# A change to a kernel

A Trainium2 kernel in raw Bass. Each change is traced through the code before it is run; then its result is given, and at the end why.

## The inputs

From the reference program:

~~~python
kernel_name = 'mk_early_fusion_d2_tok_img1024_r4_3d11f0'
~~~

The reference program's inputs, by name, type and shape:

~~~text
x: float32 [16, 3, 128, 128]
txt: float32 [16, 77, 256]
L0_tok_Wp: float32 [256, 768]
L0_tok_b: float32 [256]
L0_attn_Wq: float32 [256, 512]
L0_attn_Wkv: float32 [256, 1024]
L0_attn_Wo: float32 [512, 256]
L0_ffn_w_gate: float32 [256, 8]
L0_ffn_w_gate_up: float32 [8, 256, 2048]
L0_ffn_w_down: float32 [8, 1024, 256]
L1_attn_wq: float32 [256, 256]
L1_attn_wk: float32 [256, 256]
L1_attn_wv: float32 [256, 256]
L1_attn_wo_w: float32 [256, 256]
L1_attn_wo_b: float32 [256]
L1_ffn_attn_mask: bool [1024, 1024]
L1_ffn_Wg: float32 [256, 16]
L1_ffn_Wq: float32 [16, 256, 64]
L1_ffn_bq: float32 [16, 64]
L1_ffn_Wkv: float32 [16, 256, 128]
L1_ffn_bkv: float32 [16, 128]
L1_ffn_Wo: float32 [16, 64, 256]
L1_ffn_bo: float32 [256]
L1_ffn_ln_g: float32 [256]
L1_ffn_ln_b: float32 [256]
~~~

## The kernel

This version passes the check below. Parts that the changes do not touch are left out, as marked.

~~~python
import concourse.bass as bass
from concourse import mybir
from contextlib import ExitStack
IMAGES = 16
PATCHES = 64
TEXT = 77
SEQ = PATCHES + TEXT
D = 256
P = 128
KC = D // P
TILES = -(-IMAGES * SEQ // P)
ROWS = TILES * P
# ... lines 13 to 23 left out
EXPERTS = 8
F = 1024
FK = F // P
# ... lines 27 to 37 left out
EXPW = KC * 2 * F + FK * D
# ... lines 39 to 42 left out
C_REGION, C_FIRST, C_UPTO = 478, 486, 494
# ... lines 44 to 57 left out
def load_expert(nc, S, place, w_gu, w_down, e):
    nc.gpsimd.dma_start(place[:, 0:KC * 2 * F], w_gu[e, :, :]).then_inc(S("wexp_ld"), 16)
    nc.gpsimd.dma_start(place[:, KC * 2 * F:EXPW], w_down[e, :, :]).then_inc(S("wexp_ld"), 16)
def fusion_kernel(nc, patches, txt, pos_table, row_vectors, w_tok, w_qkv0, w_o0, w_gate, w_gu, w_down,
# ... lines 62 to 65 left out
    with ctx:
# ... lines 67 to 84 left out
        psum = ctx.enter_context(nc.psum_tensor("psum", [P, 8, 512], f32))
# ... lines 86 to 94 left out
        region = const[:, C_REGION:C_REGION + EXPERTS]
# ... lines 96 to 108 left out
        wexp = sb("wexp", [P, 2 * EXPW])
# ... lines 110 to 115 left out
        pad_tab = sb("pad_tab", [1, EXPERTS], i32)
# ... lines 117 to 119 left out
        def f32r(x):
            return x.bitcast(mybir.dt.float32r)
        sems = {}
        def S(name):
            if name not in sems:
                sems[name] = ctx.enter_context(nc.semaphore(name))
            return sems[name]
# ... lines 127 to 199 left out
        wraw = view(big, 0, EXPW)
        wraw0 = view(wexp, 0, EXPW)
        whigh = over("w_high", "wexp", 0, 2 * EXPW)
        wlow = over("w_low", "big", EXPW, 2 * EXPW)
# ... lines 204 to 257 left out
        qf = view(wexp, 3200, SEQ)
        kf = view(wexp, 3341, SEQ)
        vf = view(wexp, 10500, 2, SEQ)
        ef = view(wexp, 3623, SEQ)
        af = view(wexp, 3764, 2, SEQ)
        mf = view(wexp, 4046, 2)
        rf = view(wexp, 4048, 2)
        aofm = view(wexp, 4052, 2, 2, D)
        aofr = view(wexp, 5076, 2, 2, D)
        o1 = view(big, 0, GT, D)
        aofl = view(big, 2 * TILES * D, TILES, D)
        ys_slot, gates = tok[:, :, 0:2].bitcast(i32), tok[:, :, 2:4]
        AHEAD = 2
        LASTB = SEQ - (TILES - 1) * GB
        def by_position(rows_d, width):
            return bass.AP(rows_d.tensor, 0, [[width, POS], [SEQ * width, IMAGES], [1, width]])
        A1_CHUNKS = ((0, 2), (2, 6), (6, 12), (12, 18))
        def image_columns(x, c, lo, hi, b):
            return x.rearrange("p c (n i) -> p c n i", i=IMAGES)[:, c, lo:hi, ds(b, 1)].rearrange("p n o -> p (n o)")
        def image_rows(rows_d, lo, hi, b):
            return rows_d.rearrange("(n i) c -> n i c", i=IMAGES)[lo:hi, ds(b, 1), :]
        ROWS_X2, ROWS_X1, ROWS_A1 = (TILES * n for n in range(3))
        PRODUCT_O1 = TILES
        ROOT_3, ROOT_4, ROOT_5 = GROUPS, GROUPS + TILES // 2, GROUPS + TILES
        YG_FROM = 32 * (TILES // RING)
        TOTALS, PROBS_T, CHOICES = 1, 2, 3
        W0_HIGH, EXP_GATES, EXP_HEADS = 1, 2, 3
# ... lines 285 to 290 stand in the diff
            "moe_tok_ready",
            "v1_ones",
            "lg3_ready",
            "pr3_ready",
            "oT_ready"))}
        def images_of(t):
            return min(((t + 1) * P - 1) // SEQ, IMAGES - 1) + 1
        LASTB0 = IMAGES - 1
        assert TILES == IMAGES + 2 and all(images_of(t) <= t + 1 for t in range(TILES - 2)) and images_of(TILES - 3) < IMAGES
        block = ctx.enter_context(nc.Block())
        @block.sync
        def _(sp):
            sp.dma_start(wtok_sb, w_tok).then_inc(S("pt_ld0"), 16)
            for n in range(IMAGES // 4):
                sp.dma_start(pt_places[n].rearrange("p o k n -> p o (k n)"), patches[2 * n:2 * n + 2, :, :, :].rearrange("o p k n -> p o (k n)")).then_inc(S(f"pt_ld{n}"), 16)
                if n == 0:
                    sp.dma_start(posb, pos_table).then_inc(S("tables_ld"), 16)
                    sp.dma_start(rowv[:, 0, :], row_vectors[:, 0, :]).then_inc(S("tables_ld"), 16)
            def load_group(g, tiles):
                for s in range(2):
                    sp.wait_ge(S(f"tok_st{s}"), 32 * ((tiles + 1 - s) // 2))
                sp.dma_start(h[:, g * GT:(g + 1) * GT, :], h0_d[g * GT * P:(g + 1) * GT * P, :].rearrange("(t p) d -> p t d", p=P)).then_inc(S(f"h_ld{g}"), 16)
            for t in range(IMAGES // 2):
                sp.wait_ge(S("tok_ready"), t + 1)
                for r in range(2):
                    sp.dma_start(h0_img[2 * t + r, 0:PATCHES, :], h0s[64 * r:64 * r + 64, t % 2, :]).then_inc(S(f"tok_st{t % 2}"), 16)
                if t == 3:
                    sp.wait_ge(S("h0_st"), 16)
                    load_group(0, 3)
                    sp.dma_start(rowv[:, 1:5, :], row_vectors[:, 1:5, :]).then_inc(S("h_ld0"), 16)
                if t == 6:
                    sp.wait_ge(S("h0_st"), 48)
                    load_group(1, 6)
            load_group(2, IMAGES // 2)
            sp.dma_start(wo_sb[:, :, :], w_o0).then_inc(S("weights_ld"), 16)
            sp.dma_start(wgate_sb[:, :, :], w_gate).then_inc(S("weights_ld"), 16)
            sp.dma_start(wrout_sb[:, :, :], w_router).then_inc(S("weights_ld"), 16)
            sp.dma_start(aof_d[SEQ * HF:POS * HF, :], zeros[0:(POS - SEQ) * HF, :]).then_inc(S("zero_st"), 16)
            with sp.Fori(0, TILES // 2) as i:
                for s in range(2):
                    t = 2 * i + s
                    sp.wait_ge(S("v0_ready"), t + 2)
                    sp.dma_start(v0_d[ds(t * P, P), :], vst[:, s, :]).then_inc(S(f"v0_st{s}"), 16)
            for s in range(2):
                sp.wait_ge(S(f"v0_st{s}"), 16 * (TILES // 2 + 1))
            sp.wait_ge(S("qkv_ps"), TILES)
            sp.dma_start(wqkv1_sb, w_qkv1).then_inc(S("weights_ld"), 16)
            sp.dma_start(wo1_sb, w_o1).then_inc(S("weights_ld"), 16)
            sp.wait_ge(S("qkT_ready"), 2 * TILES + 2)
            for b in range(IMAGES):
                s = b % 2
                if b >= 2:
# ... lines 343 to 355 stand in the diff
                sp.wait_ge(S("xsT_ps"), j + 1)
                sp.dma_start(xsl[:, s, :], xs_d[ds(row, P), :]).then_inc(S(f"xsl_ld{s}"), 16)
                if j == 4:
                    sp.wait_ge(S("dve_did"), DID["moe_tok_ready"])
                    sp.dma_start(tok_d.rearrange("(t p) c -> p t c", p=P), tok[:, :, :]).then_inc(S("h2_st"), 16)
                if 4 <= j < 4 + GROUPS:
                    rows = slice((j - 4) * GT, (j - 3) * GT)
                    sp.dma_start(h2_d.rearrange("(t p) d -> p t d", p=P)[:, rows, :], h[:, rows, :]).then_inc(S("h2_st"), 16)
                if j == 10:
                    sp.wait_ge(S("h2_st"), 16 * (GROUPS + 1))
                if 10 <= j < 10 + TILES:
                    t = j - 10
                    sp.dma_start(h[:, t, :], by_position(h2_d, D)[t * GB:(t + 1) * GB, :, :]).then_inc(S("h2_ld"), 16)
                    sp.dma_start(tok[:, t, :], by_position(tok_d, 4)[t * GB:(t + 1) * GB, :, :]).then_inc(S("h2_ld"), 16)
            with sp.Fori(0, TILES // 2) as i:
                for s in range(2):
                    t = 2 * i + s
                    sp.wait_ge(S("qkr_ready"), t + 1)
                    sp.dma_start(rp[:, s, :, :], rope[:, ds(t, 1), :, :].rearrange("p o k n -> p (o k) n")).then_inc(S(f"rp_ld{s}"), 16)
            for s in range(2):
                sp.wait_ge(S(f"v1_st{s}"), 16 * (TILES // 2 + 1))
            sp.wait_ge(S("pool_did"), VRAW_ZERO)
            with sp.Fori(0, IMAGES // 2) as i:
                for s in range(2):
                    b = 2 * i + s
                    sp.wait_ge(S("pv1_ps"), b + 1)
                    sp.dma_start(v1m[:, s, :, :], image_rows(v1_d, 0, P, b).rearrange("n o (h v) -> n (o h) v", h=H1)).then_inc(S(f"v1_ld{s}"), 16)
# ... lines 383 to 403 left out
            sp.wait_ge(S("zero_st"), 16 * (EXPERTS + 1))
            for r in range(2):
                sp.sem_inc(S(f"aofl_ld{r}"), 16)
            with sp.Fori(0, GROUPS) as g:
                for r in range(2):
                    sp.wait_ge(S(f"aofl_ld{r}"), 16 * (g + 1))
                    sp.dma_start(aofl[:, ds(g * GT + r * HT, HT), :],
                                 aof_d[ds((g * GT + r * HT) * P, HT * P), :].rearrange("(n p) d -> p n d", p=P)).then_inc(S(f"aofl_ld{r}"), 16)
            for t in range(TILES):
                sp.wait_ge(S("out_ready"), t + 1)
                if t < TILES - 1:
                    sp.dma_start(out.rearrange("s b d -> b s d")[t * GB:(t + 1) * GB, :, :], o1[:, t % GT, :]).then_inc(S(f"out_st{t % GT}"), 16)
                else:
                    sp.dma_start(out.rearrange("s b d -> b s d")[SEQ - LASTB:SEQ, :, :], o1[0:LASTB * IMAGES, t % GT, :]).then_inc(S(f"out_st{t % GT}"), 16)
            for n in range(GT):
                sp.wait_ge(S(f"out_st{n}"), 16 * GROUPS)
        @block.gpsimd
        def _(pool):
            nc.gpsimd.memset(zeros[:, :], 0.0).then_inc(S("pool_did"), 1)
            nc.gpsimd.memset(ones[:, :], 1.0).then_inc(S("pool_did"), 1)
            nc.gpsimd.memset(minus16[:, :], -16.0).then_inc(S("pool_did"), 1)
            nc.gpsimd.memset(eps[:, :], 1e-5).then_inc(S("pool_did"), 1)
            def scatter(t):
                pool.wait_ge(S("slot_ready"), t + 1)
                for k in range(2):
                    nc.gpsimd.indirect_dma_start(xs_d, bass.IndirectOffsetOnAxis(slot[:, t, k:k + 1], 0), xn2(t), None).then_inc(S(f"xs_st{t % RING}"), 16)
# ... lines 430 to 436 stand in the diff
                pool.wait_ge(S(f"xsl_ld{s}"), 16)
            load_expert(nc, S, wraw, w_gu, w_down, 1)
            pool.wait_ge(S("wexp_ready"), 1)
            pool.wait_ge(S("dve_did"), DID["tables_ready"])
            for e in range(1, EXPERTS):
                at = ((e + 1) % 2) * EXPW
                pool.wait_ge(S("wexp_ld"), 32 * e + 48)
                if e >= 2:
                    done = pool.value_load(end_tab[0:1, e - 2:e - 1], min_val=2, max_val=2 * SLOT_TILES + 2)
                    pool.wait_ge(S("dn_ps"), done)
                    pool.sem_inc(S("passed"), 1)
                nc.gpsimd.tensor_copy(f32r(whigh[:, at:at + EXPW]), wraw).then_inc(S("split"), 1)
                pool.wait_ge(S("split"), e + 3)
                nc.gpsimd.tensor_tensor(f32r(wlow[:, at:at + EXPW]), wraw, whigh[:, at:at + EXPW], ALU.subtract).then_inc(S("wexp_ready"), 1)
                if e + 1 < EXPERTS:
                    pool.wait_ge(S("wexp_ready"), e + 1)
                    load_expert(nc, S, wraw, w_gu, w_down, e + 1)
            pool.wait_ge(S("h2_ld"), 32 * TILES)
            for s in range(2):
                pool.wait_ge(S(f"ys_st{s}"), 16 * ((SLOT_TILES + 1 - s) // 2 + 1))
            for t in range(TILES):
                if t >= RING:
                    pool.wait_ge(S("combined"), t - RING + 1)
                for k in range(2):
                    nc.gpsimd.indirect_dma_start(yg[:, k, t, :], None, ys_d, bass.IndirectOffsetOnAxis(ys_slot[:, t, k:k + 1], 0)).then_inc(S(f"xs_st{t % RING}"), 16)
            pool.wait_ge(S("dve_did"), DID["v1_ones"])
# ... lines 463 to 497 left out
        def _(act):
# ... lines 499 to 552 left out
            def exp0(b):
# ... lines 554 to 556 left out
                act.wait_ge(S("s0_ps"), 2 * b + 1)
                nc.scalar.activation(view(pm[:, s, Q0:Q0 + S0], 0, 2, 3 * SEQ), psum[:, 2:4, 0:3 * SEQ], ACT.Exp,
                                     bias=minus16[:, :], scale=16.0).then_inc(S("p0_ready"), 1)
                act.wait_ge(S("s0_ps"), 2 * b + 2)
                nc.scalar.activation(view(pm[:, s, 0:Q0], 0, 2, 2 * SEQ), psum[:, 0:2, 0:2 * SEQ], ACT.Exp,
                                     bias=minus16[:, :], scale=16.0).then_inc(S("p0_ready"), 1)
# ... lines 563 to 567 left out
            def first_reciprocal(b):
                s = b % 2
                act.wait_ge(S("sum0_ready"), b + 1)
                nc.scalar.activation(r0[:, s, :, :], vs[:, s, :, 1, :], ACT.Ln).then_inc(S("log_ready"), 1)
                act.wait_ge(S("log_ready"), logs.next())
                nc.scalar.activation(r0[:, s, :, :], r0[:, s, :, :], ACT.Exp, scale=-1.0).then_inc(S("r0_ready"), 1)
            def root2(t):
                act.wait_ge(S("var2_ready"), t + 2)
                nc.scalar.activation(rstd[:, t:t + 2], mv[:, t:t + 2, 1], ACT.Ln, bias=eps[:, :]).then_inc(S("log_ready"), 1)
                act.wait_ge(S("log_ready"), logs.next())
                nc.scalar.activation(rstd[:, t:t + 2], rstd[:, t:t + 2], ACT.Exp, scale=-0.5).then_inc(S("root2_ready"), 2)
            def keep_x2T(t, bank):
                act.wait_ge(S("rowsT_ps"), ROWS_X2 + t + 2)
                if t >= 2:
                    act.wait_ge(S("gate_ps"), t)
                nc.scalar.activation(xT[:, :, :, :], psum[:, bank, :].rearrange("p (t k n) -> p t k n", t=2, k=KC), ACT.Copy).then_inc(S("rowsT_ready"), 2)
            def split_first(n):
                act.wait_ge(S("wexp_ld"), 16 * 3)
                w = slice(2048 * n, 2048 * n + 2048)
                nc.scalar.activation(f32r(whigh[:, EXPW:][:, w]), wraw0[:, w], ACT.Copy).then_inc(S("split"), 1)
            logs = Count()
            nc.scalar.preload_act_table_set("natural_log_exp_and_others")
            exp0(0)
            for b in range(IMAGES):
                if b + 1 < IMAGES:
                    exp0(b + 1)
                if b >= 3 and b % 2:
                    root2(b - 3)
# ... lines 596 to 608 stand in the diff
            act.sem_inc(S("sil_ready"), 2)
            act.sem_inc(S("rowsT_ready"), 2)
            act.sem_inc(S("y_ready"), 2)
            for s in range(2):
                act.sem_inc(S(f"ys_st{s}"), 16)
            def keep_xsT(j, s):
                act.wait_ge(S("xsT_ps"), j + 3)
                nc.scalar.activation(f32r(xTh[:, s, :, :]), psum[:, 6, 0:D].rearrange("p (k n) -> p k n", k=KC), ACT.Copy).then_inc(S("xsT_ready"), 1)
            def silu(n, s):
                act.wait_ge(S("gu_ps"), n + 1)
                act.wait_ge(S("hid_ready"), n + 1)
                nc.scalar.activation(sil[:, s, :], psum[:, 2 * s, :], ACT.Silu).then_inc(S("sil_ready"), 1)
            def keep_y(j, s, i):
                act.wait_ge(S("dn_ps"), 2 * j + 4)
                act.wait_ge(S(f"ys_st{s}"), 16 * (i + 1))
                nc.scalar.activation(yst[:, s, :], psum[:, 7, 0:D], ACT.Copy).then_inc(S("y_ready"), 1)
                act.wait_ge(S("y_ready"), j + 3)
                act.dma_start(ys_d[ds(j * P, P), :], yst[:, s, :]).then_inc(S(f"ys_st{s}"), 16)
            keep_xsT(0, 0)
            keep_xsT(1, 1)
            silu(0, 0)
            silu(1, 1)
            for j in range(SLOT_TILES):
                if j + 1 < SLOT_TILES:
                    silu(2 * j + 2, 0)
                if j + 2 < SLOT_TILES:
                    keep_xsT(j + 2, j % 2)
# ... lines 636 to 656 left out
            def qkv1_step(t):
# ... lines 658 to 662 left out
                act.wait_ge(S("dve_did"), DID["v1_ones"])
# ... lines 664 to 759 left out
            def keep_x3T(t):
                s = t % 2
                act.wait_ge(S("xT_ps"), TILES + t + 1)
                if t >= 2:
                    act.wait_ge(S("gate_ps"), TILES + t - 1)
# ... lines 765 to 775 left out
            act.wait_ge(S("dve_did"), DID["lg3_ready"])
# ... lines 777 to 817 left out
        def _(dve):
            c = Count()
            def step(ins):
                ins.then_inc(S("dve_step"), 1)
                dve.wait_ge(S("dve_step"), c.next())
# ... lines 823 to 830 left out
            def normed(out_, t):
                return nc.vector.tensor_scalar(out_, h[:, t, :], mv[:, t, 0:1], rstd[:, ds(t, 1)], ALU.subtract, ALU.mult)
# ... lines 833 to 853 left out
            step(nc.vector.tensor_tensor(f32r(w0low), wqkv_sb, w0high, ALU.subtract))
            dve.sem_inc(S("dve_did"), 1)
            dve.sem_inc(S("qkn_ready"), 2)
            dve.sem_inc(S("xTl_ready"), 2)
            def low_x0T(t, s):
                dve.wait_ge(S("xT_ready"), t + 3)
                nc.vector.tensor_tensor(f32r(x0Tl[:, s, :, :]), psum[:, 5, 0:D].rearrange("p (k n) -> p k n", k=KC), xTh[:, s, :, :],
                                        ALU.subtract).then_inc(S("xTl_ready"), 1)
# ... lines 862 to 900 left out
            def bank_done(o0, gate=-1, rank=-1):
                dve.wait_ge(S("product_ps"), o0 + 1)
                if gate >= 0:
                    dve.wait_ge(S("gate_ps"), gate + 1)
                if rank >= 0:
                    dve.wait_ge(S("rank_ps"), rank + 1)
            def add_residual2(t, bank):
                step(nc.vector.tensor_tensor(h[:, t, :], psum[:, bank, 0:D], h[:, t, :], ALU.add))
            def keep_logits(t, n, bank, at=D):
                return nc.vector.tensor_copy(lg[:, t:t + n, :], psum[:, bank, at:at + n * EXPERTS].rearrange("p (t e) -> p t e", t=n))
            def place_rank(n, bank, at=D + 16):
                return nc.vector.tensor_tensor(place8[:, 0:n, :], psum[:, bank, at:at + n * EXPERTS].rearrange("p (t e) -> p t e", t=n),
                                               region.unsqueeze(1).to_broadcast([P, n, EXPERTS]), ALU.add)
# ... lines 914 to 919 left out
            def norm2(t):
                dve.wait_ge(S("root2_ready"), t + 2)
                dve.wait_ge(S("var2_ready"), t + 2)
                v, r = mv[:, t:t + 2, 1], rstd[:, t:t + 2]
                step(nc.vector.scalar_tensor_tensor(out=newton[:, 0, :], in0=v, scalar=1e-5, in1=r, op0=ALU.add, op1=ALU.mult))
                step(nc.vector.scalar_tensor_tensor(out=newton[:, 1, :], in0=newton[:, 0, :], scalar=-0.5, in1=r, op0=ALU.mult, op1=ALU.mult))
                step(nc.vector.scalar_tensor_tensor(out=r, in0=newton[:, 1, :], scalar=1.5, in1=r, op0=ALU.add, op1=ALU.mult))
                for x in (t, t + 1):
                    if x >= RING:
                        dve.wait_ge(S(f"xs_st{x % RING}"), 32 * (x // RING))
                    normed(xn2(x), x).then_inc(S("xn2_ready"), 1)
            def choose(t, n=2):
                rows, shape = slice(t, t + n), [P, n, EXPERTS]
                f_, l_ = first_of[:, 0:n, :], lead[:, 0:n]
                for k in range(2):
                    step(nc.vector.tensor_reduce(top2[:, rows, k], lg[:, rows, :], X, ALU.max))
                    step(nc.vector.tensor_tensor(f_, lg[:, rows, :], top2[:, rows, k:k + 1].to_broadcast(shape), ALU.is_equal))
                    step(nc.vector.tensor_tensor(f_, f_, lowest_first.unsqueeze(1).to_broadcast(shape), ALU.mult))
                    step(nc.vector.tensor_reduce(l_, f_, X, ALU.max))
                    step(nc.vector.tensor_tensor(oh[:, rows, k, :], f_, l_.unsqueeze(2).to_broadcast(shape), ALU.is_equal))
                    if k == 0:
                        step(nc.vector.scalar_tensor_tensor(out=lg[:, rows, :], in0=oh[:, rows, 0, :], scalar=-3e38, in1=lg[:, rows, :], op0=ALU.mult, op1=ALU.add))
                step(nc.vector.tensor_tensor(mask[:, rows, :], oh[:, rows, 0, :], oh[:, rows, 1, :], ALU.add))
                for x in range(t, t + n):
                    step(nc.vector.tensor_tensor(cum[:, x + 1, :], cum[:, x, :], mask[:, x, :], ALU.add))
                dve.sem_inc(S("mask_ready"), n)
            def give_slots(t, n=2):
                rows = slice(t, t + n)
                step(nc.vector.tensor_tensor(at8[:, 0:n, :, :], oh[:, rows, :, :], place8[:, 0:n, :].unsqueeze(2).to_broadcast([P, n, 2, EXPERTS]), ALU.mult))
                step(nc.vector.tensor_reduce(slotf[:, rows, :], at8[:, 0:n, :, :], X, ALU.add))
                step(nc.vector.tensor_copy(slot[:, rows, :], slotf[:, rows, :]))
                dve.sem_inc(S("slot_ready"), n)
            dve.wait_ge(S("qkv_ps"), TILES)
            step(nc.vector.memset(cum[:, 0, :], 0.0))
            for b in range(IMAGES):
                even = b % 2 == 0
                if b >= 2:
                    bank_done(b - 2, b - 3 if even else b - 4, b - 5 if even else b - 6)
                    add_residual2(b - 2, 0)
                    if even and b >= 4:
                        m = keep_logits(b - 4, 2, 0)
                        if b >= 6:
                            m = place_rank(2, 0)
                        step(m)
                    dve.sem_inc(S("bank_read"), 1)
                    stats2(b - 2)
                if b >= 1:
# ... lines 967 to 973 stand in the diff
                if b >= 4 and even:
# ... lines 975 to 1016 stand in the diff
            step(nc.vector.tensor_scalar(lastj, endf[:, EXPERTS - 1:EXPERTS], -1.0, None, ALU.add))
            step(nc.vector.tensor_scalar(jm, tile_no, lastj, None, ALU.min))
            over_j = jm.unsqueeze(2).to_broadcast([P, SLOT_TILES, EXPERTS])
            step(nc.vector.tensor_tensor(cmpj, over_j, endf.unsqueeze(1).to_broadcast([P, SLOT_TILES, EXPERTS]), ALU.is_ge))
            step(nc.vector.tensor_reduce(ej, cmpj, X, ALU.add))
            step(nc.vector.tensor_scalar(moe_tab[:, 0, :], ej[0:1, :], 1.0, None, ALU.add))
            step(nc.vector.tensor_tensor(atj, cmpj, nt.unsqueeze(1).to_broadcast([P, SLOT_TILES, EXPERTS]), ALU.mult))
            step(nc.vector.tensor_reduce(fromj, atj, X, ALU.add))
            step(nc.vector.tensor_tensor(fromj, jm, fromj, ALU.subtract))
            step(nc.vector.tensor_scalar(ej2, ej, float(REGION), None, ALU.mult))
            step(nc.vector.scalar_tensor_tensor(out=moe_tab[:, 2, :], in0=fromj[0:1, :], scalar=float(P), in1=ej2[0:1, :], op0=ALU.mult, op1=ALU.add))
            step(nc.vector.tensor_scalar(ej2, ej, 1.0, None, ALU.is_ge))
            for e in range(2, EXPERTS):
                step(nc.vector.scalar_tensor_tensor(out=ej2, in0=ej, scalar=float(e), in1=ej2, op0=ALU.is_ge,
                                                    op1=ALU.add if e % 2 else ALU.subtract, **({} if e % 2 else {"reverse1": True})))
            step(nc.vector.tensor_scalar(ej2, ej2, -float(EXPW), float(EXPW), ALU.mult, ALU.add))
            step(nc.vector.tensor_copy(moe_tab[:, 1, :], ej2[0:1, :]))
            step(nc.vector.tensor_scalar(end_tab[:, :], endf[0:1, :], 2.0, 2.0, ALU.mult, ALU.add))
            dve.sem_inc(S("dve_did"), 1)
            step(nc.vector.tensor_tensor(gmix, top2[:, :, 1], top2[:, :, 0], ALU.subtract))
            dve.sem_inc(S("dve_did"), 1)
            step(nc.vector.scalar_tensor_tensor(out=shiftf, in0=startf, scalar=float(P), in1=region, op0=ALU.mult, op1=ALU.subtract))
            step(nc.vector.tensor_tensor(to_ys, oh, shiftf.unsqueeze(1).unsqueeze(2).to_broadcast([P, TILES, 2, EXPERTS]), ALU.mult))
            step(nc.vector.tensor_reduce(top2, to_ys, X, ALU.add))
            step(nc.vector.tensor_tensor(slotf, slotf, top2, ALU.add))
            step(nc.vector.tensor_copy(ys_slot, slotf))
            dve.sem_inc(S("dve_did"), 1)
            dve.wait_ge(S("act_did"), EXP_GATES)
            step(nc.vector.tensor_scalar(gsum, gmix, 1.0, None, ALU.add))
# ... lines 1046 to 1057 stand in the diff
                dve.wait_ge(S("xsT_ready"), j + 3)
                nc.vector.tensor_tensor(f32r(xTl[:, s, :, :]), psum[:, 6, 0:D].rearrange("p (k n) -> p k n", k=KC), xTh[:, s, :, :],
                                        ALU.subtract).then_inc(S("xTl_ready"), 1)
            def hidden(n, s):
                dve.wait_ge(S("sil_ready"), n + 3)
                dve.wait_ge(S("hidT_ps"), n + 1)
                nc.vector.tensor_tensor(hid[:, s, :], sil[:, s, :], psum[:, 2 * s + 1, :], ALU.mult).then_inc(S("hid_ready"), 1)
            def keep_hidT(n, s):
                dve.wait_ge(S("hidT_ps"), n + 3)
                dve.wait_ge(S("dn_ps"), n + 1)
                t_ = psum[:, 4 + s, :].rearrange("p (k n) -> p k n", k=4)
                step(nc.vector.tensor_copy(f32r(hidTh[:, s, :, :]), t_))
                nc.vector.tensor_tensor(f32r(hidTl[:, s, :, :]), t_, hidTh[:, s, :, :], ALU.subtract).then_inc(S("hidT_ready"), 1)
            low_xT(0, 0)
            low_xT(1, 1)
            hidden(0, 0)
            hidden(1, 1)
            keep_hidT(0, 0)
            hidden(2, 0)
            keep_hidT(1, 1)
            for j in range(1, SLOT_TILES):
                if j + 1 < SLOT_TILES:
                    low_xT(j + 1, (j + 1) % 2)
                hidden(2 * j + 1, 1)
                keep_hidT(2 * j, 0)
                if j + 1 < SLOT_TILES:
                    hidden(2 * j + 2, 0)
# ... lines 1085 to 1098 left out
            def scale1(p_):
                rows = slice(2 * p_, 2 * p_ + 2)
# ... lines 1101 to 1111 left out
            dve.sem_inc(S("dve_did"), 1)
# ... lines 1113 to 1119 left out
            def rope_step(t):
# ... lines 1121 to 1129 left out
                step(nc.vector.tensor_tensor(o_[:, :, 0, :], ra[:, :, 0, :], ra[:, :, 1, :], ALU.subtract))
# ... lines 1131 to 1141 left out
            def less_max(b, s, u):
# ... lines 1143 to 1147 left out
                for at, lo, n in ((FIRST_AT[u % 2], 0, P), (LAST_AT[u % 2], P, REST)):
                    m = nc.vector.tensor_tensor(wts[:, s, u // 2, at:at + 4 * n].rearrange("p (a h j) -> p a h j", a=2, h=2), sc[:, :, :, lo:lo + n],
                                                best.rearrange("p (a h) -> p a h", a=2).unsqueeze(3).to_broadcast([P, 2, 2, n]), ALU.subtract)
# ... lines 1151 to 1200 left out
            def scale3(p_):
                rows = slice(2 * p_, 2 * p_ + 2)
# ... lines 1203 to 1213 left out
            dve.wait_ge(S("gate_ps"), 2 * TILES)
# ... lines 1215 to 1218 left out
            step(nc.vector.tensor_tensor(lg3, lg3, over16(rstd[:, :]), ALU.subtract))
            dve.sem_inc(S("dve_did"), 1)
# ... lines 1221 to 1224 left out
            dve.sem_inc(S("dve_did"), 1)
# ... lines 1226 to 1241 left out
            dve.sem_inc(S("dve_did"), 1)
# ... lines 1243 to 1310 left out
            def scale5(p_):
                rows = slice(2 * p_ % GT, 2 * p_ % GT + 2)
# ... lines 1313 to 1328 left out
        def _(pe):
# ... lines 1330 to 1352 left out
            def qkv_tile(t, s, first=False, last=False):
                pe.wait_ge(S("xTl_ready"), t + 3)
                if first:
                    pe.wait_ge(S("dve_did"), DID["w0low_ready"])
# ... lines 1357 to 1376 left out
            def scores0(b, u):
                if b == 0 and u == 1:
                    pe.wait_ge(S("qkT_ready"), 2 * TILES + 2)
                if b > 0:
                    pe.wait_ge(S("p0_ready"), 2 * b - u)
                if u == 0 and b >= 3:
                    pe.wait_ge(S("bank_read"), b - 2)
# ... lines 1384 to 1392 left out
                m.then_inc(S("s0_ps"), 1)
# ... lines 1394 to 1399 left out
            def values0(b):
                s = b % 2
                pe.wait_ge(S("p0_ready"), 2 * b + 2)
# ... lines 1403 to 1419 left out
            def o0_tile(t, bank):
                pe.wait_ge(S("ao0_ready"), images_of(t))
                for k in range(4):
                    m = nc.tensor.matmul(psum[:, bank, 0:D], aoT[:, k, t * P:(t + 1) * P], wo_sb[:, k, :], start=(k == 0), stop=(k == 3))
                m.then_inc(S("product_ps"), 1)
            def x2T_pair(t, bank):
                for x in (t, t + 1):
                    pe.wait_ge(S("xn2_ready"), x + 1)
                    for k in range(KC):
                        m = nc.tensor.transpose(psum[:, bank, ((x - t) * KC + k) * P:((x - t) * KC + k + 1) * P], xn2(x)[:, k * P:(k + 1) * P], ident)
                    m.then_inc(S("rowsT_ps"), 1)
            def gate_pair(t, bank, at=D):
                pe.wait_ge(S("rowsT_ready"), ROWS_X2 + t + 2)
                for x in range(2):
                    for k in range(KC):
                        m = nc.tensor.matmul(psum[:, bank, at + x * EXPERTS:at + (x + 1) * EXPERTS], xT[:, x, k, :], wgate_sb[:, k, :], start=(k == 0), stop=(k == KC - 1))
                    m.then_inc(S("gate_ps"), 1)
            def rank_tiles(t, n, bank, at=D + 16):
                pe.wait_ge(S("mask_ready"), t + n)
                o_ = psum[:, bank, at:at + n * EXPERTS]
                nc.tensor.matmul(o_, tri, mask[:, t:t + n, :].rearrange("p t e -> p (t e)"), start=True, stop=False)
                nc.tensor.matmul(o_, ones[:, :], cum[:, t:t + n, :].rearrange("p t e -> p (t e)"), start=False, stop=True).then_inc(S("rank_ps"), n)
            pe.wait_ge(S("weights_ld"), 16 * 3)
            scores0(0, 1)
            scores0(0, 0)
            for b in range(IMAGES):
                if b + 1 < IMAGES:
                    scores0(b + 1, 1)
# ... lines 1448 to 1478 stand in the diff
            pe.sem_inc(S("product_ps"), 2)
            pe.sem_inc(S("xsT_ps"), 2)
            pe.sem_inc(S("hidT_ps"), 2)
            pe.sem_inc(S("dn_ps"), 2)
            def xsT_tile(j, s, i):
                pe.wait_ge(S(f"xsl_ld{s}"), 16 * (i + 1))
                pe.wait_ge(S("xTl_ready"), TILES + j + 2)
                for k in range(KC):
                    m = nc.tensor.transpose(psum[:, 6, k * P:(k + 1) * P], xsl[:, s, k * P:(k + 1) * P], ident)
                m.then_inc(S("xsT_ps"), 1)
            def gu_half(n, s, half, at):
                pe.wait_ge(S("hid_ready"), n + 1)
                for a in range(2):
                    for k in range(KC):
                        for n, (x_, w_) in enumerate(((xTh, whigh), (xTl, whigh), (xTh, wlow))):
                            m = nc.tensor.matmul(psum[:, 2 * half + a, :], f32r(x_[:, s, k, :]), f32r(w_[:, ds(at + k * 2 * F + a * F + half * 512, 512)]),
                                                 start=(k == 0 and n == 0), stop=(k == KC - 1 and n == 2))
                m.then_inc(S("gu_ps"), 1)
            def hidT_half(n, half):
                pe.wait_ge(S("hid_ready"), n + 3)
                pe.wait_ge(S("hidT_ready"), n + 1)
                for k in range(4):
                    m = nc.tensor.transpose(psum[:, 4 + half, k * P:(k + 1) * P], hid[:, half, k * P:(k + 1) * P], ident)
                m.then_inc(S("hidT_ps"), 1)
            def down_half(n, half, at):
                pe.wait_ge(S("hidT_ready"), n + 3)
                for k in range(4):
                    for n, (x_, w_) in enumerate(((hidTh, whigh), (hidTl, whigh), (hidTh, wlow))):
# ... lines 1507 to 1511 left out
            def place_of(j):
                return pe.value_load(moe_tab[0:1, 1, ds(j, 1)], min_val=0, max_val=EXPW)
            def expert_tile(j, s, i, ready, before, at, nxt=True, carry=True):
                pe.wait_ge(S("wexp_ready"), ready)
# ... lines 1516 to 1528 left out
            pe.wait_ge(S("dve_did"), DID["tables_ready"])
# ... lines 1530 to 1533 left out
            pe.wait_ge(S("wexp_ready"), ready)
# ... lines 1535 to 1582 left out
            def scores1(b, s, u):
# ... lines 1584 to 1586 left out
                for r in range(2):
                    half = slice(64 * r, 64 * r + 64)
# ... lines 1589 to 1696 left out
            def router_tile(t):
# ... lines 1698 to 1700 left out
                m.then_inc(S("gate_ps"), 1)
# ... lines 1702 to 1711 left out
            pe.wait_ge(S("dve_did"), DID["pr3_ready"])
# ... lines 1713 to 1716 left out
            pe.wait_ge(S("dve_did"), DID["oT_ready"])
# ... lines 1718 to 1841 left out
~~~

## The check

Each version is built for the chip and then run in the instruction-level simulator with its race detector on. The run must end, and the outputs must be finite and agree with the reference within bounds. A version can fail by a data race, a semaphore race, a deadlock, NaN or inf, wrong values, a read of memory that it has not written, or a refusal by the build. The simulator fills memory that was never written with NaN and refuses most reads of bytes that still belong to an earlier tile.

## Change 1, to the kernel above

~~~diff
--- before.py
+++ after.py
@@ -285,6 +285,7 @@
         FILLS, VRAW_ZERO, H_BIAS = 4, 5, 6
         DID = {name: n + 1 for n, name in enumerate((
             "w0low_ready",
+            "pads_ready",
             "tables_ready",
             "gmix_ready",
             "ys_slot_ready",
@@ -343,13 +344,14 @@
                     sp.wait_ge(S("v0_ps"), b - 1)
                 sp.dma_start(vm[:, s, :], v0_d[b * SEQ:b * SEQ + P, :]).then_inc(S(f"v0_ld{s}"), 16)
                 sp.dma_start(vrest[:, s, :], v0_d[b * SEQ + P:b * SEQ + P + KR, :].unsqueeze(0).to_broadcast([CH0, KR, INNER])).then_inc(S(f"v0_ld{s}"), 16)
-            sp.wait_ge(S("dve_did"), DID["tables_ready"])
+            sp.wait_ge(S("dve_did"), DID["pads_ready"])
             for e in range(EXPERTS):
                 end = sp.value_load(pad_tab[0:1, e:e + 1], min_val=e * REGION, max_val=e * REGION + ROWS)
                 sp.dma_start(xs_d[ds(end, P), :], zeros[:, :]).then_inc(S("zero_st"), 16)
             for r in range(RING):
                 sp.wait_ge(S(f"xs_st{r}"), 32 * len(range(r, TILES, RING)))
             sp.wait_ge(S("zero_st"), 16 * (EXPERTS + 1))
+            sp.wait_ge(S("dve_did"), DID["tables_ready"])
             for j in range(SLOT_TILES):
                 s = j % 2
                 row = sp.value_load(moe_tab[0:1, 2, j:j + 1], min_val=0, max_val=EXPERTS * REGION - P)
@@ -430,7 +432,17 @@
             for n, (at, w_) in enumerate(((0, w_gu[0, :, 0:2048]), (2048, w_gu[0, :, 2048:4096]), (4096, w_down[0, :, :]))):
                 pool.wait_ge(S("v0_ps"), 2 * n + 1)
                 nc.gpsimd.dma_start(wraw0[:, at:at + 2048], w_).then_inc(S("wexp_ld"), 16)
+            def low_first(n):
+                pool.wait_ge(S("split"), n + 1)
+                w = slice(2048 * n, 2048 * n + 2048)
+                return nc.gpsimd.tensor_tensor(f32r(wlow[:, EXPW:][:, w]), wraw0[:, w], whigh[:, EXPW:][:, w], ALU.subtract)
             for t in range(TILES):
+                if t == TILES - 8:
+                    pool.wait_ge(S("s0_ps"), 2 * IMAGES)
+                    low_first(0)
+                    low_first(1)
+                if t == TILES - 6:
+                    low_first(2).then_inc(S("wexp_ready"), 1)
                 scatter(t)
             pool.wait_ge(S("product_ps"), TILES)
             for s in range(2):
@@ -596,13 +608,16 @@
                 if b in (8, 10, 12):
                     split_first((b - 8) // 2)
                 keep_vs0(b)
+                if b == IMAGES - 1:
+                    first_reciprocal(b)
                 if b >= 3 and b % 2:
                     keep_x2T(b - 3, 1)
-                first_reciprocal(b)
+                if b < IMAGES - 1:
+                    first_reciprocal(b)
             root2(IMAGES - 2)
+            keep_x2T(IMAGES - 2, 1)
             root2(IMAGES)
-            keep_x2T(IMAGES - 2, 1)
-            keep_x2T(IMAGES, 5)
+            keep_x2T(IMAGES, 7)
             act.wait_ge(S("dve_did"), DID["gmix_ready"])
             nc.scalar.activation(gmix, gmix, ACT.Exp).then_inc(S("act_did"), 1)
             act.sem_inc(S("xsT_ready"), 2)
@@ -967,7 +982,7 @@
                     if b >= 2:
                         dve.wait_ge(S("ao0_ready"), b - 1)
                     divide0(b - 1)
-                if b >= 3 and not even:
+                if b >= 3 and not even and b + 1 < IMAGES:
                     norm2(b - 3)
                 if b >= 6 and even:
                     give_slots(b - 6)
@@ -975,42 +990,50 @@
                     choose(b - 4)
                 clip_sums0(b)
             T10, T12, T14, T16 = TILES - 8, TILES - 6, TILES - 4, TILES - 2
+            norm2(T12)
             dve.wait_ge(S("ao0_ready"), IMAGES - 1)
             divide0(IMAGES - 1)
-            bank_done(T14, T12 + 1, T10 + 1)
-            add_residual2(T14, 0)
-            keep_logits(T12, 2, 0)
+            dve.wait_ge(S("rank_ps"), T10 + 2)
             step(place_rank(2, 0))
-            dve.sem_inc(S("bank_read"), 1)
+            give_slots(T10)
+            bank_done(T14)
+            add_residual2(T14, 2)
             bank_done(T14 + 1)
-            add_residual2(T14 + 1, 2)
-            dve.sem_inc(S("bank_read"), 1)
+            add_residual2(T14 + 1, 3)
             stats2(T14, 2)
             bank_done(T16)
-            add_residual2(T16, 3)
-            give_slots(T10)
+            add_residual2(T16, 4)
+            norm2(T14)
             bank_done(T16 + 1)
-            add_residual2(T16 + 1, 4)
+            add_residual2(T16 + 1, 5)
             stats2(T16, 2)
-            norm2(T14)
+            dve.wait_ge(S("gate_ps"), T12 + 2)
+            step(keep_logits(T12, 2, 6, 0))
+            choose(T12)
             norm2(T16)
-            choose(T12)
-            bank_done(T16 + 1, T16 + 1)
-            step(keep_logits(T14, 4, 0))
-            choose(T14, 4)
-            bank_done(T16 + 1, T16 + 1, T12 + 1)
+            dve.wait_ge(S("rank_ps"), T12 + 2)
             step(place_rank(2, 2, 0))
             give_slots(T12)
-            bank_done(T16 + 1, T16 + 1, T16 + 1)
-            step(place_rank(4, 6, 0))
-            give_slots(T14, 4)
+            dve.wait_ge(S("gate_ps"), T14 + 2)
+            step(keep_logits(T14, 2, 0, 0))
+            choose(T14)
+            dve.wait_ge(S("gate_ps"), T16 + 2)
+            step(keep_logits(T16, 2, 3, 0))
+            choose(T16)
+            dve.wait_ge(S("rank_ps"), T14 + 2)
+            step(place_rank(2, 1, 0))
+            give_slots(T14)
+            dve.wait_ge(S("rank_ps"), T16 + 2)
+            step(place_rank(2, 0, 0))
+            give_slots(T16)
             dve.wait_ge(S("pe_did"), TOTALS)
             total = psum[:, 7, 0:EXPERTS]
+            step(nc.vector.tensor_tensor(pad_tab[:, :], psum[0:1, 7, 0:EXPERTS], region[0:1, :], ALU.add))
+            dve.sem_inc(S("dve_did"), 1)
             step(nc.vector.tensor_tensor(cmp, total.unsqueeze(2).to_broadcast([P, EXPERTS, TILES]),
                                          q128.unsqueeze(1).to_broadcast([P, EXPERTS, TILES]), ALU.is_gt))
             step(nc.vector.tensor_reduce(nt, cmp, X, ALU.add))
             step(nc.vector.tensor_scalar(nt, nt, 1.0, None, ALU.max))
-            step(nc.vector.tensor_tensor(pad_tab[:, :], psum[0:1, 7, 0:EXPERTS], region[0:1, :], ALU.add))
             step(nc.vector.tensor_tensor(sum8, up_to, nt.unsqueeze(1).to_broadcast([P, EXPERTS, EXPERTS]), ALU.mult))
             step(nc.vector.tensor_reduce(endf, sum8, X, ALU.add))
             step(nc.vector.tensor_tensor(startf, endf, nt, ALU.subtract))
@@ -1046,12 +1069,6 @@
             step(nc.vector.reciprocal(gates[:, :, 0], gsum))
             step(nc.vector.tensor_tensor(gates[:, :, 1], gmix, gates[:, :, 0], ALU.mult))
             dve.sem_inc(S("dve_did"), 1)
-            dve.wait_ge(S("s0_ps"), 2 * IMAGES)
-            for n in range(3):
-                dve.wait_ge(S("split"), n + 1)
-                w = slice(2048 * n, 2048 * n + 2048)
-                m = nc.vector.tensor_tensor(f32r(wlow[:, EXPW:][:, w]), wraw0[:, w], whigh[:, EXPW:][:, w], ALU.subtract)
-            m.then_inc(S("wexp_ready"), 1)
             dve.sem_inc(S("hid_ready"), 2)
             dve.sem_inc(S("hidT_ready"), 2)
             def low_xT(j, s):
@@ -1448,31 +1465,34 @@
                     scores0(b + 1, 0)
                 values0(b)
                 if b >= 1:
-                    if b + 1 < IMAGES:
-                        pe.wait_ge(S("p0_ready"), 2 * b + 4)
                     odd = b % 2 == 1
+                    if b + 1 == IMAGES:
+                        break
+                    pe.wait_ge(S("p0_ready"), 2 * b + 4)
                     if b >= 3 and odd:
                         x2T_pair(b - 3, 1)
-                    if b + 1 == IMAGES:
-                        pe.wait_ge(S("bank_read"), b - 1)
                     o0_tile(b - 1, 0)
                     if b >= 5 and odd:
                         rank_tiles(b - 5, 2, 0)
                     if b >= 3 and odd:
                         gate_pair(b - 3, 0)
             T10, T12, T14, T16 = TILES - 8, TILES - 6, TILES - 4, TILES - 2
-            o0_tile(T14 + 1, 2)
-            o0_tile(T16, 3)
+            o0_tile(T14, 2)
+            pe.wait_ge(S("bank_read"), IMAGES - 2)
+            rank_tiles(T10, 2, 0)
+            o0_tile(T14 + 1, 3)
+            x2T_pair(T12, 1)
             pe.wait_ge(S("vs0_kept"), IMAGES)
-            o0_tile(T16 + 1, 4)
+            gate_pair(T12, 6, 0)
+            o0_tile(T16, 4)
+            o0_tile(T16 + 1, 5)
             x2T_pair(T14, 1)
-            pe.wait_ge(S("bank_read"), IMAGES - 1)
-            gate_pair(T14, 0)
-            x2T_pair(T16, 5)
-            gate_pair(T16, 0, D + 16)
-            pe.wait_ge(S("bank_read"), IMAGES)
+            gate_pair(T14, 0, 0)
             rank_tiles(T12, 2, 2, 0)
-            rank_tiles(T14, 4, 6, 0)
+            x2T_pair(T16, 7)
+            gate_pair(T16, 3, 0)
+            rank_tiles(T14, 2, 1, 0)
+            rank_tiles(T16, 2, 0, 0)
             pe.wait_ge(S("mask_ready"), TILES)
             nc.tensor.matmul(psum[:, 7, 0:EXPERTS], ones[:, :], cum[:, TILES, :], start=True, stop=True).then_inc(S("pe_did"), 1)
             pe.sem_inc(S("rowsT_ps"), 2)
~~~

### Trace

1. The hunks, in order:
   - DID gains "pads_ready" between "w0low_ready" and "tables_ready".
   - SP waits pads_ready for the `pad_tab` loads and zero DMAs, then tables_ready before `moe_tab`.
   - Pool gains `low_first` (reads wraw0 and upper whigh, writes upper wlow) at t=10 and t=12, and takes over `wexp_ready` += 1.
   - ACT: at b=15 `first_reciprocal` precedes `keep_x2T(12,1)`. Afterwards the order is root2(14), keep_x2T(14,1), root2(16), keep_x2T(16,7).
   - DVE: norm2(12) leaves the loop, the tail reads banks 2, 3, 4, 5, 6, 0, 3, 1, 0, and `pad_tab` is computed earlier with a dve_did increment.
   - DVE loses the wlow block with its s0_ps and split waits.
   - PE: the loop breaks after values0(15), and the tail is rebuilt over banks 0 to 7.

2. Constants. 16*141 = 2256 rows give TILES = 18, so T10, T12, T14, T16 are 10, 12, 14, 16. EXPW = 4096 + 2048 = 6144.

3. Do the dve_did values still match? The increments come as w0low (1), pads (2), tables (3), gmix (4), ys_slot (5), moe_tok (6). The printed waits all use names. `pad_tab` is stepped before increment 2, and `moe_tab` and `end_tab` before increment 3. SP reads `moe_tab` only after its new tables_ready wait. The numbering agrees.

4. PE loop end. b=14 does o0_tile(13,0). At b=15 the break removes x2T(12), o0(14), rank(10) and gate(12). The tail issues all four, and tiles 14 to 17 are each multiplied once. Product counts 15, 16, 17, 18 go to banks 2, 3, 4, 5, and DVE adds from the same banks.

5. Banks 2 and 3 held scores for exp0(15). `values0(15)` waits p0_ready 32, so both exps have finished. Bank 0 for rank(10): DVE increments bank_read for b=2..15, which is 14 in all, and the last follows the bank-0 read of tile 13. PE waits exactly 14. mask_ready 12 comes from choose(10) at b=14. DVE reads columns D+16 under rank_ps 12, the default `at` on both sides. That read is ordered.

6. Does norm2(12) after the loop starve anything? It waits root2_ready 14. ACT issues root2(12) at the head of b=15, needing var2_ready 14, which stats2(13) gives inside DVE's b=15. ACT then runs keep_vs0(15) and first_reciprocal(15), which needs sum0_ready 16 from `clip_sums0(15)`, still ahead of norm2(12) on DVE. PE's o0(15) needs ao0_ready 15, from work DVE does before norm2(12); where that semaphore is incremented is left out. There is no cycle.

7. x2T(12,1) waits xn2_ready 14. Bank 1 was last read by exp0(15) and keep_x2T(10), both already waited for. keep_x2T(12) needs gate_ps 12, reached at b=13. gate_pair(12,6,0) waits rowsT_ready 14 and follows vs0_kept 16. DVE later reads bank 6 at offset 0 after gate_ps 14.

8. o0(16,4) needs images_of(16) = 16, hence divide0(15), which precedes every tail bank read on DVE. Banks 4 and 5 come after vs0_kept 16. The values0 banks are left out, though the old tail used 4, 5 and 6 after the same wait. Bank 7 comes later still.

9. x2T(14,1): gate(12) already waited rowsT_ready 14, so ACT has left bank 1. xn2_ready 16 needs norm2(14), which needs root2(14), which needs stats2(14,2) after product 16. All come earlier on their queues. keep_x2T(14) needs gate_ps 14, already produced. It stands before root2(16) on ACT; norm2(16) stands after norm2(14) on DVE, so they do not block each other.

10. gate(14,0,0): could DVE still be reading rank(10) in bank 0? xn2_ready 16 follows `step(place_rank(2, 0))` on DVE, so that read is complete. rank(12) in bank 2 waits mask_ready 14, behind the bank-2 residual read. gate(16,3) waits rowsT_ready 18, behind the bank-3 read. rank(14) in bank 1 follows rowsT_ready 16. rank(16) in bank 0 waits mask_ready 18, after keep_logits(14) read bank 0. Totals in bank 7 follow rowsT_ready 18, so keep_x2T(16,7) is done. Each start=True clears bits of a bank with no open group, consistent with the zero-region rule on the Trainium skill's PSUM page.

11. DVE's tail waits run gate 14, rank 14, gate 16, gate 18, rank 16, rank 18. PE issues gate 12, gate 14, rank 12, gate 16, rank 14, rank 16. rank(12) needs choose(12), which DVE reaches before waiting gate 16. rank(14) needs choose(14), before DVE waits gate 18. There is no crossing. Splitting choose(14,4) in two keeps the cum order 15, 16, 17, 18.

12. Ring waits. norm2(16) stands before give_slots(12) in both versions, so the old pass implies it needs scatters no later than 11 (RING itself is left out). give_slots(10) precedes norm2(14) in both versions too. Pool holds scatter(10) behind s0_ps 32 and split 2. PE gives s0_ps 32 at b=14, and ACT gives split by b=10. ACT's splits need wexp_ld 48, issued before Pool's tile loop. This closes without a cycle.

13. low_first data. split n+1 implies that ACT had waited wexp_ld 48, so wraw0 is loaded and that slice of whigh written. Lower whigh shares bytes with wraw0, but Pool overwrites it only after wexp_ready 1. low_first(0) and (1) carry no increment; the third, later in Pool's FIFO and on the same partition-to-core mapping, does. Each core finishes its share in turn, and completion needs all eight. Operands are SBUF only, and Pool already runs this f32r subtract form.

14. Do bytes under upper wlow still live when Pool writes them? They are `big` columns 12288 to 18431. The old write came after product_ps 18; the new one comes after s0_ps 32 only. If aoT reached there, o0 tiles would read overwritten data. The allocation lines are left out. The printed guards point the other way: s0_ps 32 was the explicit guard of this region, while product_ps TILES guards `wraw` at columns 0 to 6143. That fits score operands above and aoT (9216 elements) below. No printed line shows an overlap.

15. Removed DVE waits. s0_ps 32 is implied by product 18, since PE issues those products later. split 3 is now waited by Pool before wexp_ready, which PE waits. hid_ready 2 still follows every DVE tail read, so the gu matmuls cannot enter banks 0 to 3 early. Later uses of bank_read (total now 14, formerly 16) are not printed.

16. Weighing: every printed bank reuse and wait closes. The riskiest new access is Pool's early write of upper wlow, closed by `pool.wait_ge(S("s0_ps"), 2 * IMAGES)` as far as the printed lines show. The forecast is a pass.

Verdict before the run: it passes the check (chance of passing: 82 in 100).

### Result

The version passed the check. It also gave the right result on a Trainium2 chip.

## Why change 1 passed

A near version failed with a data race:

~~~text
PsumBankConflict: PSUM bank conflict (core 0): DVE READ(psum) and the earlier PE WRITE(psum) both use PSUM bank 0, partitions 0-31, and nothing orders them: the earlier instruction is PE instruction #1452 and engine DVE is only synchronized with PE instructions through #1440.
Prior Instruction I-7881 :  PE Matmult out=[dt.float32@psum_set+264:[[4096, 128], [1, 8]]] in=[dt.float32@wgate_sb_set+8:[[16, 128], [1, 8]], dt.float32@xbuf_set+896:[[1024, 128], [1, 128]]] start_tensor_calc=False stop_tensor_calc=True tile_size=(128, 128) tile_position=(0, 0)  update:S[gate_ps]++1
[cut]
~~~

From that version to this one (the hunks that bear on the fault; 4 others are left out):

~~~diff
--- before.py
+++ after.py
@@ -1007,5 +1009,5 @@
             stats2(T16, 2)
             dve.wait_ge(S("gate_ps"), T12 + 2)
-            step(keep_logits(T12, 2, 0))
+            step(keep_logits(T12, 2, 6, 0))
             choose(T12)
             norm2(T16)
@@ -1014,5 +1016,5 @@
             give_slots(T12)
             dve.wait_ge(S("gate_ps"), T14 + 2)
-            step(keep_logits(T14, 2, 6, 0))
+            step(keep_logits(T14, 2, 0, 0))
             choose(T14)
             dve.wait_ge(S("gate_ps"), T16 + 2)
@@ -1480,10 +1483,10 @@
             o0_tile(T14 + 1, 3)
             x2T_pair(T12, 1)
-            gate_pair(T12, 0)
             pe.wait_ge(S("vs0_kept"), IMAGES)
+            gate_pair(T12, 6, 0)
             o0_tile(T16, 4)
             o0_tile(T16 + 1, 5)
             x2T_pair(T14, 1)
-            gate_pair(T14, 6, 0)
+            gate_pair(T14, 0, 0)
             rank_tiles(T12, 2, 2, 0)
             x2T_pair(T16, 7)
~~~

PSUM bank 0 in the rebuilt PE tail is where the near version raced. PE writes rank(10) there with `rank_tiles(T10, 2, 0)`, and DVE reads it with `step(place_rank(2, 0))`.

The near version issued `gate_pair(T12, 0)` into that bank. That pair waits rowsT_ready 14, which comes through xn2_ready 14 from `norm2(T12)`. DVE runs `norm2(T12)` before `place_rank`, so nothing held the gate writes behind the read.

The message fits. Offset 264 is 256 + 8, the second tile of the pair, with `update:S[gate_ps]++1`. Counting on from #1440 as the end of rank(10), 4 matmuls of o0(15), 4 transposes and 4 gate matmuls end at #1452. The DVE read is unnamed but likely that `place_rank`.

This version sends gate(12) to bank 6. The gate(14) pair takes bank 0 and waits rowsT_ready 16, so it needs xn2_ready 16 from `norm2(T14)`, which follows `step(place_rank(2, 0))`. The deciding rule, from the message and the PSUM page of the Trainium skill: two engines on one bank and quadrant must be ordered, even at different columns.

The trace in hindsight. The forecast was right. Step 10 decided it: it orders gate(14) in bank 0 after the `place_rank` read through xn2_ready 16. Step 7 places gate(12) in bank 6 but does not state that bank 0 would have raced.

Step 1 is false: "the tail reads banks 2, 3, 4, 5, 6, 0, 3, 1, 0". The code reads 0, 2, 3, 4, 5, 6, 2, 0, 3, 1, 0, then 7. Steps 5 and 10 treat the omitted rank read in bank 0. For the one in bank 2, step 10 treats only the PE write before it, and step 11 lists the wait on it as "rank 14". Step 11's lists are also incomplete: DVE's tail waits on gate_ps and rank_ps begin with rank_ps 12, and PE's tail issues rank(10) before gate(12). Adding them makes no crossing, since rank(10) waits only for bank_read 14 and mask_ready 12, both raised inside DVE's loop.

Step 14 rested on left-out allocation lines and a guess at where aoT lies. Steps 6, 8, 12 and 15 also touch unprinted lines. The pass in the simulator and the right result on the chip settle those doubts for this version.

To carry over. When a tail of matmuls is given new PSUM banks, follow each write's waits back to the other engine's last read of that whole bank. A semaphore that the reading engine raised before that read does not order the write, even when the columns differ.
